# A change to a kernel

A Trainium2 kernel in raw Bass. Each change is traced through the code before it is run; then its result is given, and at the end why.

## The inputs

From the reference program:

~~~python
kernel_name = 'mk_rec_standalone_d1_rec_r8_0dc4d7'
~~~

The reference program's inputs, by name, type and shape:

~~~text
r_x_idx: int32 [2048, 26]
L0_rec_embed_table: float32 [26, 12500, 16]
L0_rec_w1_table: float32 [26, 12500]
L0_rec_w1_bias: float32 [1]
L0_rec_mlp_w1: float32 [416, 400]
L0_rec_mlp_b1: float32 [400]
L0_rec_mlp_w2: float32 [400, 400]
L0_rec_mlp_b2: float32 [400]
L0_rec_mlp_w3: float32 [400, 1]
L0_rec_mlp_b3: float32 [1]
L0_rec_cin_w0: float32 [128, 26, 26]
L0_rec_cin_w1: float32 [128, 128, 26]
L0_rec_cin_w2: float32 [128, 128, 26]
L0_rec_lin_w: float32 [384, 1]
L0_rec_lin_b: float32 [1]
~~~

## The kernel

This version passes the check below. Parts that the changes do not touch are left out, as marked.

~~~python
from contextlib import ExitStack
import numpy as np
import concourse.bass as bass
from concourse import mybir
F32 = mybir.dt.float32
F32R = mybir.dt.float32r
F16 = mybir.dt.float16
I32 = mybir.dt.int32
ALU = mybir.AluOpType
ACT = mybir.ActivationFunctionType
AX = mybir.AxisListType
P = 128
# ... lines 13 to 18 stand in the diff
PIECES = 4
EARLY = 18
# ... lines 21 to 46 stand in the diff
            for j in range(GROUPS[g]):
                a, b = sorted((first[g] + i, first[g] + j))
                row = i * GROUPS[g] + j
                if a == b:
                    to_sq[row, g, place[a, a]] = 1.0
                else:
                    to_sq[row, g, place[a, b]] = 0.5
                    to_sq[row, g, place[a, a]] = -0.5
                    to_sq[row, g, place[b, b]] = -0.5
    cross_sq = np.zeros((P, 2, P), np.float32)
    for n, (a, b) in enumerate(cross):
# ... lines 58 to 73 stand in the diff
    N, F = x_idx.shape
    R = rows.shape[1]
    D = R - 1
    V = rows.shape[0] // F
    K = cin_w0.shape[0]
    H = mlp_w1.shape[1]
    T = N // P
    HALF = F // 2
    N1, N2, N3 = GROUPS
    F2, F3 = N1, N1 + N2
    NW = sum(n * (n + 1) // 2 for n in GROUPS)
    ROW1 = NW
    NROW = NW + 1
    ORD = [N1 * N1, N2 * N2, N3 * N3]
    X12, X13, X23 = N1 * N2, N1 * N3, N2 * N3
    NX_ = X12 + X13 + X23
    WO = [0, ORD[0], ORD[0] + ORD[1]]
    XO = sum(ORD)
    LINO = XO + NX_
# ... lines 93 to 99 stand in the diff
    NPROD = NX + NU
    RING = 3
    C8 = D // 2
    STEP = 32
    LO = 2 * STEP
    HR = H - 3 * P
    REST = LO + HR + 1
    HALF_P = P // 2
# ... lines 108 to 114 stand in the diff
        def psum(name):
# ... lines 116 to 128 stand in the diff
        idx_wrap = sb("idx_wrap", [P, T, F])
        row_base = sb("row_base", [P, F], I32)
        row_ix = idx_raw
        EMB = 4
        emb = [sb(f"emb{t}", [P, F, R]) for t in range(EMB)]
        by_pos = sb("by_pos", [P, D, STEP])
        xt = [sb(f"xt{b}", [P, 2, 4, P], F32R) for b in range(2)]
        x32 = [sb(f"x32_{b}", [P, 4, P]) for b in range(2)]
        z_hi = sb("z_hi", [P, NC, BANK], F32R)
# ... lines 138 to 143 left out
        prod_sum = sums[:, 2 * BANK:3 * BANK]
        pick = sb("pick", [P, 2, sum(CK)], F32R)
        tables = sb("tables", [P, tables_np.shape[1]])
        o = P
        ident = tables[:, 0:P]
        to_sq = tables[:, o:o + 3 * P].rearrange("p (g w) -> p g w", g=3)
# ... lines 150 to 159 stand in the diff
        w0 = room_a[:, 0:F * F].rearrange("p (f g) -> p f g", g=F)
        LW = COLS * R
        w1_space = sb("w1_space", [P, 2 * LW])
        w1 = w1_space[:, 0:K * F].rearrange("p (k f) -> p k f", f=F)
        m1_space = sb("m1_space", [P, 2 * LW])
        m1_raw = m1_space[:, 0:C8 * H].rearrange("p (c h) -> p c h", h=H)
# ... lines 166 to 185 left out
        assert LINO + NCOL <= 3 * BANK
        ap_ = sums[:, 0:LINO]
        bp = sums[:, LINO:LINO + NCOL]
        y12 = m1_space[0:X12, 0:NX_]
# ... lines 190 to 207 stand in the diff
        m2_raw = sb("m2_raw", [P, 4, H])
        m2_hi = sb("m2_hi", [P, 3, H], F32R)
# ... lines 210 to 219 left out
        first = sb("first", [P, T])
# ... lines 221 to 227 left out
        yl_dram = nc.dram_tensor("yl_scratch", (F, 2 * NX_), F32).ap()
        key_dram = nc.dram_tensor("key_scratch", (T * LOOKS, P), F16).ap()
        ps_s = [psum(f"ps_s{c}") for c in range(RING)]
        ps_t = psum("ps_t")
        ps_q = [psum("ps_q0"), psum("ps_q1")]
        ps_mlp = psum("ps_mlp")
        ps_y = psum("ps_y")
# ... lines 235 to 237 left out
        m1_zeroed, const_ready, moved_zeroed = sem("m1_zeroed"), sem("const_ready"), sem("moved_zeroed")
        w2_in, w1_in, w0_in = [sem(f"w2_in{h}") for h in range(2)], [sem(f"w1_in{h}") for h in range(2)], sem("w0_in")
# ... lines 240 to 250 stand in the diff
        zt_hi_ready, zt_lo_ready = sem("zt_hi_ready"), sem("zt_lo_ready")
        m1_hi_ready, m2_hi_ready = sem("m1_hi_ready"), sem("m2_hi_ready")
        m1_lo_ready, m2_lo_ready, bias_ready = sem("m1_lo_ready"), sem("m2_lo_ready"), sem("bias_ready")
        look_zeroed, look_in, look_step = sem("look_zeroed"), [sem(f"look_in{i}") for i in range(LOOKS)], sem("look_step")
# ... lines 255 to 294 left out
        def looked_by(t):
            return min(LOOKS * t + 2, look_no(T, 0))
        LOOK_SPLIT = {3: 0, 5: 1, 7: 2, 9: 3}
        ROWS = {0: 0, 3: 1, 6: 2, 9: 3}
        KEYS = {3: 1, 6: 2, 8: 3}
        PICKED = {3: 0, 6: 1, 9: 2}
# ... lines 301 to 309 stand in the diff
            n_a, here = GROUPS[g], {"y12": y12, "y13": y13, "y23": y23}[name]
            run = n_c * n_d
            order = [[run, n_a], [n_a * run, n_b]] if ab else [[run, n_b * n_a]]
            eng.dma_start(bass.AP(y_dram[n].tensor, y_dram[n].offset, order + [[1, run]]),
                          here[:, c0:c0 + run]).then_inc(y_stored[n], 16)
        def move(eng, n):
            name, g, c0, col, ab, n_b, n_c, n_d = BLOCKS[n]
# ... lines 317 to 321 left out
        def move_lin(eng, g, col, n, row, offset, st_a):
            n_a = GROUPS[g]
            eng.dma_start(moved[0:n_a * n_a, g, LINO + col:LINO + col + n],
                          bass.AP(yl_dram.tensor, yl_dram.offset + row * 2 * NX_ + offset,
                                  [[st_a, n_a], [2 * NX_, n_a], [1, n]])).then_inc(moved_in[g], 16)
        @block.sync
        def _(sp):
# ... lines 329 to 335 left out
            for h in range(2):
                ls = slice(HALF_P * h, HALF_P * (h + 1))
                sp.dma_start(w1[0:HALF_P, ls], cin_w1[0:HALF_P, ls]).then_inc(w1_in[h], 16)
                if h == 0:
# ... lines 340 to 347 stand in the diff
            sp.wait_ge(m2_zeroed, 1)
            sp.dma_start(m2_raw[:, 0:3, :], mlp_w2[0:3 * P, :].rearrange("(c k) h -> k c h", k=P)).then_inc(m2_in, 16)
            for r in (0, 32, LO):
                sp.dma_start(m2_raw[r:r + HR, 3, :], mlp_w2[3 * P:H, :]).then_inc(m2_in, 16)
            for r in (32, LO):
                sp.dma_start(m2_raw[r + HR:r + HR + 1, 3, :], mlp_b2.rearrange("(o h) -> o h", o=1)).then_inc(m2_in, 16)
            for n, copies in enumerate((1, 1, 1, 2, 2, 3)):
                sp.wait_ge(y_copied, copies)
                leave(sp, n)
            sp.wait_ge(moved_zeroed, 1)
# ... lines 358 to 372 stand in the diff
                sp.wait_ge(moved_in[g], 16 * MOVES[g])
            sp.wait_ge(keys_stored, 16)
            for t, i0, i1 in ((FIRST_LOOK - 1, 0, AHEAD), (FIRST_LOOK, AHEAD, AHEAD + LOOKS)):
                sp.dma_start(key_first[:, i0:i1, :].rearrange("p i n -> p (i n)"),
                             key_dram[LOOKS * t:LOOKS * t + i1 - i0, :].rearrange(
                                 "r n -> (r n)").partition_broadcast(P)).then_inc(keys_first_in, 16)
            sp.wait_ge(look_zeroed, 1)
# ... lines 380 to 385 stand in the diff
                for r, r_end in ((0, 112), (112, P - 1)):
                    sp.dma_start(look_raw[i][r:r_end, :], rows[at + r * COLS:at + r_end * COLS, :].rearrange(
                        "(p c) r -> p (c r)", c=COLS)).then_inc(look_in[i], 16)
                sp.dma_start(look_raw[i][P - 1:P, 0:LAST * R], rows[at + (P - 1) * COLS:at + V, :].rearrange(
# ... lines 390 to 400 left out
        def _(pool):
            pool.iota(row_base[:], pattern=[[V, F]], base=0, channel_multiplier=0).then_inc(base_ready, 1)
            for t in range(T):
# ... lines 404 to 408 left out
                for f in [*range(F - LOOKS), *range(F - LOOKS + looks(t), F)]:
                    pool.indirect_dma_start(emb[t % EMB][:, f, :], None, rows,
                                            bass.IndirectOffsetOnAxis(row_ix[:, t, f:f + 1], 0)
                                            ).then_inc(gathered[t] if t < T - 1 or f < EARLY else gathered_late, 16)
        def within(mat, g, width):
            n, s = GROUPS[g], sum(GROUPS[:g])
            base = mat
            return bass.AP(base.tensor, base.offset + s * width + s, [list(base.ap)[0], [width, n], [1, n]])
        def across(mat, g, h, width, swapped=False):
            n, m = GROUPS[g], GROUPS[h]
# ... lines 419 to 425 stand in the diff
                act.dma_start(lin[:, c:c + 1], lin_w[c * K:(c + 1) * K, :]).then_inc(lin_in, 16)
            act.wait_ge(idx0_in, 16)
            for h in range(2):
                ls = slice(HALF_P * h, HALF_P * (h + 1))
                act.dma_start(w2[HALF_P:P, ls], cin_w2[HALF_P:P, ls]).then_inc(w2_in[h], 16)
            act.wait_ge(w2_in[0], 16 * 2)
            for h in range(2):
                ls = slice(HALF_P * h, HALF_P * (h + 1))
                act.dma_start(w1[HALF_P:P, ls], cin_w1[HALF_P:P, ls]).then_inc(w1_in[h], 16)
            act.wait_ge(lin_in, 16 * 3)
            act.activation(m_lin2[:, F:F + 1], lin[:, 1:2], ACT.Copy).then_inc(m_copied, 1)
            act.wait_ge(m_done, 1)
            act.activation(m_lin2[:, 0:F], ps_y[:, 0:F], ACT.Copy).then_inc(m_copied, 1)
# ... lines 439 to 445 stand in the diff
            for g in range(3):
                act.activation(ap_[:, WO[g]:WO[g] + ORD[g]].rearrange("p (i j) -> p i j", j=GROUPS[g]),
                               within(w0, g, F), ACT.Copy).then_inc(ap_ready, 1)
            act.wait_ge(m2_in, 16 * 6)
            act.activation(m2_hi[:], m2_raw[:, 0:3, :], ACT.Copy).then_inc(m2_hi_ready, 1)
            act.activation(m2_rest[:], m2_raw[0:REST, 3, :], ACT.Copy).then_inc(m2_hi_ready, 1)
            def sum_first(t):
                act.activation(first_all[:], emb[t % EMB][:, :, D], ACT.Copy,
                               accum_out=first[:, t:t + 1]).then_inc(row_sums, 1)
# ... lines 455 to 472 stand in the diff
                rs = slice(LO * h, LO * (h + 1))
                act.activation(xt[t % 2][rs, h], x_bank(t)[rs, :].rearrange("p (c n) -> p c n", c=4),
                               ACT.Copy).then_inc(hi_ready, 1)
            def x_full(t):
                act.wait_ge(lo_ready, x_no(t, NX))
                ps = x_bank(t)[:].rearrange("p (c n) -> p c n", c=4)
                act.activation(x32[t % 2][:], ps, ACT.Copy)
                act.activation(x_two[:], ps, ACT.Copy).then_inc(x32_ready, 1)
            def square(t, u):
                q, c = divmod(u, NC)
                ps, k = s_bank(t, u), (P, P, LIN)[c]
# ... lines 484 to 490 stand in the diff
                    act.activation(left[0:k, q % 2, :], ps[0:k, :], ACT.Square)
                act.activation(ps[0:k, :], ps[0:k, :], ACT.Square).then_inc(hi_ready, 1)
            def hidden1(t):
                act.wait_ge(h1_done, t + 1)
                if t == 0:
                    act.wait_ge(const_ready, CONSTS)
# ... lines 497 to 536 left out
            for g in range(3):
                act.activation(bp[:, WO[g]:WO[g] + ORD[g]].rearrange("p (i j) -> p i j", j=GROUPS[g]),
                               within(b_a, g, F + 1), ACT.Copy).then_inc(bp_ready, 1)
            act.activation(bp[:, LINO:NCOL], b_a[:, :, F], ACT.Copy).then_inc(bp_ready, 1)
            act.wait_ge(y_blocks, 1)
            act.activation(y12, ps_mlp[0:X12, 0:NX_], ACT.Copy).then_inc(y_copied, 1)
            act.wait_ge(y_blocks, 2)
            act.activation(y13, ps_y[0:X13, 0:X13 + X23], ACT.Copy).then_inc(y_copied, 1)
            act.activation(y23, ps_y[0:X23, X13 + X23:X13 + 2 * X23], ACT.Copy).then_inc(y_copied, 1)
            act.wait_ge(yl_block, 1)
# ... lines 547 to 553 stand in the diff
            act.wait_ge(moved_zeroed, 1)
# ... lines 555 to 564 stand in the diff
            act.wait_ge(by_row_done, 1)
            for n, k in enumerate(ORD + [F, P, NX_ - P]):
                w = NW if n == 3 else NROW
                act.activation(by_row[0:k, n, 0:w], by_row_ps(n)[0:k, 0:w], ACT.Copy).then_inc(by_row_copied, 1)
# ... lines 569 to 580 stand in the diff
            act.activation(zw_hi[:, 0, 0:NROW], ps_t[:, 0:NROW], ACT.Copy).then_inc(zw_hi_ready, 1)
# ... lines 582 to 588 left out
        def _(dve):
# ... lines 590 to 616 left out
            dve.tensor_scalar(look_step1[:], look_col[:], 1.0 / WIDE, (0.5 - WIDE / 2) / WIDE, ALU.mult,
                              ALU.add).then_inc(look_step, 1)
            dve.wait_ge(look_step, 6)
            dve.tensor_scalar(look_step2[:], look_step1[:], MAGIC, None, ALU.add).then_inc(look_step, 1)
            dve.wait_ge(look_step, 7)
            dve.tensor_scalar(look_share[:], look_step2[:], -MAGIC, None, ALU.add).then_inc(look_step, 1)
            dve.wait_ge(look_step, 8)
            dve.scalar_tensor_tensor(look_key[:], look_share[:], float(P), look_row[:], ALU.mult,
                                     ALU.add).then_inc(look_step, 1)
            dve.scalar_tensor_tensor(look_place[:], look_share[:], -float(WIDE), look_col[:], ALU.mult,
                                     ALU.add).then_inc(look_step, 1)
# ... lines 628 to 646 stand in the diff
                low = dve.tensor_tensor(m1_lo[0:LO, c], m1_raw[0:LO, 2 * c, :], m1_hi[0:LO, 2 * c, :].bitcast(F32),
                                        ALU.subtract)
            low.then_inc(m1_lo_ready, 1)
            dve.wait_ge(m1_hi_ready, 2)
            for c in range(C8 // 2):
                low = dve.tensor_tensor(m1_lo[LO:P, c], m1_raw[0:LO, 2 * c + 1, :],
                                        m1_hi[0:LO, 2 * c + 1, :].bitcast(F32), ALU.subtract)
            low.then_inc(m1_lo_ready, 1)
# ... lines 655 to 659 left out
            for c in range(3):
                low = dve.tensor_tensor(m2_lo[:, c], m2_raw[:, c, :], m2_hi[:, c].bitcast(F32), ALU.subtract)
# ... lines 662 to 667 left out
            def x_low(t, h):
                dve.wait_ge(hi_ready, x_no(t, h) + 1)
                rs, to = slice(LO * h, LO * (h + 1)), slice(LO * (1 - h), LO * (2 - h))
                dve.tensor_tensor(xt[t % 2][to, h], x_bank(t)[rs, :].rearrange("p (c n) -> p c n", c=4),
                                  xt[t % 2][rs, h].bitcast(F32), ALU.subtract).then_inc(lo_ready, 1)
            def z_low(t, u):
                k = CK[u % NC]
                dve.wait_ge(hi_ready, s_no(t, u) + 1)
                ps = s_bank(t, u)[0:k, :]
# ... lines 677 to 794 left out
            def pick_row(t, i):
# ... lines 796 to 801 left out
                dve.scalar_tensor_tensor(by_place, place.unsqueeze(2).to_broadcast([P, WIDE, R]),
                                         look_place[:, t, i:i + 1], by_place, ALU.is_equal,
                                         ALU.mult).then_inc(look_masked, 1)
                dve.wait_ge(look_masked, n + 1)
                dve.tensor_reduce(emb[t % EMB][:, F - LOOKS + i, :], by_place.rearrange("p c r -> p r c"), AX.X,
                                  ALU.add).then_inc(looked, 1)
            dve.wait_ge(b_copied, 2)
            for g, h, c, n in ACROSS:
                dve.tensor_tensor(bp[:, XO + c:XO + c + n].rearrange("p (i j) -> p i j", j=GROUPS[h]),
                                  across(b_a, g, h, F + 1), across(b_a, g, h, F + 1, True),
                                  ALU.add).then_inc(bp_ready, 1)
# ... lines 813 to 829 stand in the diff
            for c, k in ((1, P), (2, LIN)):
                dve.scalar_tensor_tensor(zw_lo[0:k, c, 0:NROW], by_row_ps(c + 3)[0:k, 0:NROW], 0.5,
# ... lines 832 to 843 stand in the diff
            dve.tensor_tensor(zw_lo[:, 0, 0:NROW], ps_t[:, 0:NROW], zw_hi[:, 0, 0:NROW].bitcast(F32),
                              ALU.subtract).then_inc(zw_lo_ready, 1)
# ... lines 846 to 870 left out
        def _(pe):
# ... lines 872 to 874 left out
            for g in range(F):
                mm = pe.matmul(ps_y[:, g:g + 1], w2[:, :, g], lin[:, 2:3], start=True, stop=True)
# ... lines 877 to 880 left out
            for f in range(F):
                c = (f % HALF) * (F + 1)
                mm = pe.matmul(ps_q[f // HALF][:, c:c + F + 1], w1[:, :, f], m_lin2[:], start=True, stop=True)
            mm.then_inc(b_done, 1)
            pe.wait_ge(tables_in, 16)
            pe.wait_ge(look_step, 10)
# ... lines 887 to 905 stand in the diff
                               swapped(ap_, c, n, m), start=True, stop=True)
            mm.then_inc(yl_block, 1)
            for g, ps in enumerate((ps_q[0], ps_q[1], ps_t)):
                ws = slice(WO[g], WO[g] + ORD[g])
# ... lines 910 to 915 stand in the diff
                t0, n0 = divmod((NU + 1) * t + n - RING, NU + 1)
                if t0 >= 0:
                    pe.wait_ge(lo_ready, NPROD * t0 + NX + n0)
            def x_all(t):
                wait_for_bank(t, 0)
                pe.wait_ge(by_pos_ready, 2 * (t + 1))
                for c in range(4):
                    mm = pe.transpose(x_bank(t)[:, c * P:(c + 1) * P],
# ... lines 924 to 935 left out
            def main(t, u):
                q, c = divmod(u, NC)
                g, k = NQ * t + q, CK[c]
                ps = ps_q[q % 2][0:NROW, :]
# ... lines 940 to 943 left out
                hi_x, lo_x = z_hi[0:k, c, :], z_lo[0:k, c, :]
                hi_w, lo_w = zw_hi[0:k, c, 0:NROW], zw_lo[0:k, c, 0:NROW]
                pe.matmul(ps, hi_w, lo_x, start=(c == 0), stop=False)
                pe.matmul(ps, lo_w, hi_x, start=False, stop=False)
                mm = pe.matmul(ps, hi_w, hi_x, start=False, stop=(c == NC - 1))
                if c == 1:
# ... lines 950 to 958 stand in the diff
                    mm.then_inc(quad_done, 1)
# ... lines 960 to 965 left out
            def sum_last():
# ... lines 967 to 970 left out
                for n, (mat, k, signal, value) in enumerate(parts):
                    pe.wait_ge(signal, value)
                    for j in range(QUAD):
                        mm = pe.matmul(ps_y[:, YCOL + t:YCOL + t + 1], mat[0:k, j * P:(j + 1) * P], ones[0:k, :],
# ... lines 975 to 986 left out
            def hidden1(t):
# ... lines 988 to 992 left out
                for c in range(C8 // 2):
                    mm = pe.matmul(ps_mlp[:, 0:H], x_two[:, c, :], m1_lo[:, c, :], start=False,
                                   stop=(c == C8 // 2 - 1))
                mm.then_inc(h1_done, 1)
            def hidden1_transposed(t):
                pe.wait_ge(h1_ready, t + 1)
                for c, k in ((0, P), (1, P), (2, P), (3, REST)):
                    mm = pe.transpose(ps_mlp[0:k, c * P:(c + 1) * P], h1[:, c * P:c * P + k], ident)
                mm.then_inc(h1t_done, 1)
            def hidden2(t):
# ... lines 1003 to 1010 left out
                mm = pe.matmul(ps_mlp[:, 0:H], h1t_rest[:], m2_rest[:], start=False, stop=True)
                mm.then_inc(h2_done, 1)
            def look_rows(t, i):
# ... lines 1014 to 1019 left out
                for j in range(SHARES):
                    ws = slice(j * WIDE * R, min((j + 1) * WIDE, COLS) * R)
                    o = ps_y[:, 0:ws.stop - ws.start]
                    pe.matmul(o, one_hot[n % 2][:, j, :], look_hi[i][:, ws], start=(j == 0), stop=False)
                    mm = pe.matmul(o, one_hot[n % 2][:, j, :], look_lo[i][:, ws], start=False, stop=(j == SHARES - 1))
                mm.then_inc(rows_out, 1)
            x_all(0)
# ... lines 1027 to 1033 stand in the diff
                    pe.matmul(o, ap_[:, col:col + k], lin[:, 0:1], start=(n % 4 == 0), stop=False)
                    pe.matmul(o, ident[0:k, 0:k], fm[0:k, j:j + 1], start=False, stop=False)
            pe.wait_ge(m1_hi_ready, 2)
            keep_warm(ps_s[2], WARM)
            for g in range(3):
                pe.wait_ge(total_ready, g + 1)
                for n, col, k in (blocks[0], blocks[3], blocks[2], blocks[1], blocks[5], blocks[4]):
                    mm = pe.matmul(by_row_ps(n)[0:k, 0:NW], total[0:ORD[g], g, col:col + k], to_sq[0:ORD[g], g, 0:NW],
# ... lines 1042 to 1054 stand in the diff
            pe.matmul(za, cross_sq[:, 0, :], by_row[:, 4, 0:NROW], start=False, stop=False)
            pe.matmul(za, cross_sq[0:NX_ - P, 1, :], by_row[0:NX_ - P, 5, 0:NROW], start=False,
# ... lines 1057 to 1063 stand in the diff
                    more = after is not None and after < T - 1
                    if more and u == 11:
# ... lines 1066 to 1100 left out
    emb = np.ascontiguousarray(inputs["L0_rec_embed_table"])
    first = np.ascontiguousarray(inputs["L0_rec_w1_table"])
# ... lines 1103 to 1114 left out
~~~

## The check

Each version is built for the chip and then run in the instruction-level simulator with its race detector on. The run must end, and the outputs must be finite and agree with the reference within bounds. A version can fail by a data race, a semaphore race, a deadlock, NaN or inf, wrong values, a read of memory that it has not written, or a refusal by the build. The simulator fills memory that was never written with NaN and refuses most reads of bytes that still belong to an earlier tile.

## Change 1, to the kernel above

~~~diff
--- before.py
+++ after.py
@@ -13,6 +13,7 @@
 BANK = 512
 QUAD = BANK // P
 GROUPS = (9, 9, 8)
+RUN, SHIFT, RUNS = 10, 8, 3
 LOOKS = 4
 FIRST_LOOK = 2
 AHEAD = 2
@@ -21,26 +22,30 @@
 COLS = 98
 WIDE = 26
 SHARES = 4
+def place_of(f):
+    return f + (RUN - SHIFT) * (0 if f < RUN else 1 if f < SHIFT + RUN else 2)
+def field_at(c):
+    return SHIFT * (c // RUN) + c % RUN
 def look_tables():
     rows = np.arange(P)[:, None] + P * np.arange(SHARES)[None, :]
     return rows.astype(np.float32), np.broadcast_to(np.arange(WIDE, dtype=np.float32), (P, WIDE))
-def pair_tables(f_all, step, low, lin_row):
+def pair_tables(step, low, lin_row):
     first = [sum(GROUPS[:g]) for g in range(3)]
     within = [(first[g] + i, first[g] + j) for g in range(3) for i in range(GROUPS[g]) for j in range(i, GROUPS[g])]
-    cross = [(first[g] + i, first[h] + j) for g, h in ((0, 1), (0, 2), (1, 2))
+    cross = [(first[g] + i, first[h] + j) for g, h in ((0, 2), (1, 2), (0, 1))
              for i in range(GROUPS[g]) for j in range(GROUPS[h])]
     nw = len(within)
     place = {p: n for n, p in enumerate(within)}
-    columns = within + [None, cross[-1]] + cross[:-1] + [(x,) for x in range(f_all)]
+    one = RUNS * RUN
+    pairs = [tuple(place_of(x) for x in pair) for pair in within + cross[-1:] + cross[:-1]]
+    columns = pairs[:nw] + [(one,)] + pairs[nw:] + [(c,) for c in range(one)] + [()] * (step - one)
     pick = np.zeros((P, 2, len(columns)), np.float32)
     for e in range(2):
         for c, pair in enumerate(columns):
-            if pair is None:
-                pick[f_all, e, c] = pick[low + f_all, e, c] = 1.0
-            else:
-                for x in pair:
-                    pick[step * e + x, e, c] = 1.0
-                    pick[low + step * e + x, e, c] = 1.0
+            for x in pair:
+                r = x if x == one else step * e + x
+                pick[r, e, c] = 1.0
+                pick[low + r, e, c] = 1.0
     to_sq = np.zeros((P, 3, P), np.float32)
     for g in range(3):
         for i in range(GROUPS[g]):
@@ -58,16 +63,20 @@
         for x in (a, b):
             cross_sq[n % P, n // P, place[x, x]] = -0.5
     cross_sq[(len(cross) - 1) % P, 1, P - 1] = 0.5
-    put = np.zeros((P, lin_row + f_all), np.float32)
-    for x in range(f_all):
-        put[x, lin_row + x] = 1.0
+    put = np.zeros((P, lin_row + step), np.float32)
+    for x in range(sum(GROUPS)):
+        put[x, lin_row + place_of(x)] = 1.0
     fm = np.zeros((P, 5), np.float32)
     for g in range(3):
         n = GROUPS[g]
         fm[0:n * n, g] = 0.5 * (1.0 - np.eye(n)).reshape(-1)
     fm[:, 3] = 1.0
     fm[0:len(cross) - P, 4] = 1.0
-    flat = [np.eye(P, dtype=np.float32), to_sq, cross_sq, put, fm, *look_tables()]
+    own = np.zeros((P, 2 * GROUPS[0]), np.float32)
+    b0, b1, n1, n2, n3 = RUN - GROUPS[0], SHIFT * (RUNS - 1) - GROUPS[0], *GROUPS
+    own[0:n1 * n3, n1:n1 + n2] = 1.0
+    own[n1 * n3 + b0 * n3:n1 * n3 + b1 * n3, 0:n1] = 1.0
+    flat = [np.eye(P, dtype=np.float32), to_sq, cross_sq, put, fm, own, *look_tables()]
     return pick.reshape(P, -1), np.concatenate([x.reshape(P, -1) for x in flat], axis=1)
 def deepfm_cin_kernel(nc, x_idx, rows, w1_bias, mlp_w1, mlp_b1, mlp_w2, mlp_b2, mlp_w3, mlp_b3,
                       cin_w0, cin_w1, cin_w2, lin_w, lin_b, out):
@@ -93,7 +102,9 @@
     NCOL = LINO + F
     NC = 3
     LIN = 96
-    CK = [P, P, LIN + F]
+    CK = [P, P, P]
+    ONE = RUNS * RUN
+    O13, O23, O12 = 0, X13, X13 + X23
     NQ = 4
     NU = NQ * NC
     NX = 2
@@ -108,7 +119,7 @@
     LAST = V - COLS * (P - 1)
     YCOL = BANK - T
     assert COLS * P >= V > COLS * (P - 1) and WIDE * SHARES >= COLS and WIDE * R <= YCOL and K * F <= 2 * COLS * R
-    assert K == P and F < STEP and 2 * LO == P and STEP * 3 + F <= NROW < P and NX_ - P - 1 == LIN and D == 16 and N % P == 0 and F == sum(GROUPS) and X12 <= P
+    assert K == P and F < STEP and 2 * LO == P and ONE < STEP and STEP * 3 + ONE < NROW < P and LIN == 3 * STEP and NX_ - P - 1 == LIN and D == 16 and N % P == 0 and F == sum(GROUPS) and X12 <= P
     with ExitStack() as ctx:
         def sb(name, shape, dt=F32):
             return ctx.enter_context(nc.sbuf_tensor(name, shape, dt))
@@ -116,13 +127,13 @@
             return ctx.enter_context(nc.psum_tensor(name, [P, BANK], F32))
         def sem(name):
             return ctx.enter_context(nc.semaphore(name))
-        BLOCKS = (("y12", 0, 0, WO[1], True, N2, N1, N2),
-                  ("y12", 0, X12, XO + X12 + X13, True, N2, N1, N3),
-                  ("y12", 1, X12 + X13, XO + X12, False, N1, N2, N3),
+        BLOCKS = (("y12", 0, O12, WO[1], True, N2, N1, N2),
+                  ("y12", 0, O13, XO + O23, True, N2, N1, N3),
+                  ("y12", 1, O23, XO + O13, False, N1, N2, N3),
                   ("y13", 0, 0, WO[2], True, N3, N1, N3),
-                  ("y13", 2, X13, XO, False, N1, N3, N2),
+                  ("y13", 2, X13, XO + O12, False, N1, N3, N2),
                   ("y23", 1, 0, WO[2], True, N3, N2, N3))
-        pick_np, tables_np = pair_tables(F, STEP, LO, LIN)
+        pick_np, tables_np = pair_tables(STEP, LO, LIN)
         pick_dram = nc.inline_tensor(pick_np, name="pick_table").ap()
         tables_dram = nc.inline_tensor(tables_np, name="weight_tables").ap()
         idx_raw = sb("idx_raw", [P, T, F], I32)
@@ -150,10 +161,12 @@
         o += 3 * P
         cross_sq = tables[:, o:o + 2 * P].rearrange("p (c w) -> p c w", c=2)
         o += 2 * P
-        put = tables[:, o:o + LIN + F]
-        o += LIN + F
+        put = tables[:, o:o + P]
+        o += P
         fm = tables[:, o:o + 5]
         o += 5
+        own_place = tables[:, o:o + F3]
+        o += F3
         share_row = tables[:, o:o + SHARES]
         o += SHARES
         place = tables[:, o:o + WIDE]
@@ -190,18 +203,18 @@
         y13 = m1_space[0:X13, NX_:NX_ + X13 + X23]
         y23 = m1_space[0:X23, NX_ + X13 + X23:NX_ + X13 + 2 * X23]
         yl = m1_space[0:F, LW:LW + 2 * NX_]
-        t_moved = sb("t_moved", [X12, 2, N3])
-        t_own = sb("t_own", [X12, N3])
-        t_part = sb("t_part", [X12, N3])
-        t_pad = sb("t_pad", [X12, LIN + F])
+        t_moved = sb("t_moved", [P, 2, F3])
+        t_own = sb("t_own", [P, F3])
+        t_part = sb("t_part", [P, F3])
+        t_sum = sb("t_sum", [P, F3])
+        t_high = sb("t_high", [P, N1], F32R)
         w2_space = w2[:].rearrange("p k f -> p (k f)")
         moved = w2_space[:, 0:3 * NCOL].rearrange("p (g c) -> p g c", g=3)
         total = w2_space[:, 3 * NCOL:6 * NCOL].rearrange("p (g c) -> p g c", g=3)
         by_row = sb("by_row", [P, 6, P])
         zw_hi = sb("zw_hi", [P, NC, P], F32R)
         zw_lo = sb("zw_lo", [P, NC, P], F32R)
-        zt_hi = sb("zt_hi", [P, 3 * STEP + P], F32R)
-        zt_lo = sb("zt_lo", [P, 3 * STEP + P], F32R)
+        zt = sb("zt", [P, LIN + P], F32R)
         m1_hi = sb("m1_hi", [P, C8, H], F32R)
         m1_lo = sb("m1_lo", [P, C8 // 2, H], F32R)
         x_two = sb("x_two", [P, 4, P], F32R)
@@ -240,11 +253,10 @@
         lin_in, m1_in, m2_in, small_in = sem("lin_in"), sem("m1_in"), sem("m2_in"), sem("small_in")
         m_done, m_copied, b_done, b_copied = sem("m_done"), sem("m_copied"), sem("b_done"), sem("b_copied")
         ap_ready, bp_ready = sem("ap_ready"), sem("bp_ready")
-        t_copied = sem("t_copied")
         y_blocks, yl_block, s_blocks = sem("y_blocks"), sem("yl_block"), sem("s_blocks")
         y_copied, y_stored = sem("y_copied"), [sem(f"y_stored{n}") for n in range(7)]
         moved_in, t_in = [sem(f"moved_in{g}") for g in range(3)], sem("t_in")
-        t_step, total_ready = sem("t_step"), sem("total_ready")
+        t_turned, t_step, total_ready = sem("t_turned"), sem("t_step"), sem("total_ready")
         by_row_done, by_row_copied = sem("by_row_done"), sem("by_row_copied")
         za_done, zlin_done = sem("za_done"), sem("zlin_done")
         zw_hi_ready, zw_lo_ready = sem("zw_hi_ready"), sem("zw_lo_ready")
@@ -301,9 +313,16 @@
         ROWS_0 = {5: 0, 7: 1, 9: 2, 11: 3}
         KEYS_0 = {3: 0, 5: 1, 7: 2, 9: 3}
         PICKED_0 = {7: 0, 9: 1, 11: 2}
-        CONSTS = 10
+        CONSTS = 8
+        EARLY_AT, LATE_AT = place_of(EARLY), place_of(F - LOOKS)
         WARM, WARM_FIRST = 8, 4
         MOVES = [3 + 2, 2 + 2, 1 + 2]
+        B0, B1 = RUN - N1, SHIFT * (RUNS - 1) - F2
+        ROWS_AC, ROWS_BC = slice(0, X13), slice(X13 + B0 * N3, X13 + B1 * N3)
+        assert ROWS_BC.stop <= P
+        T_HIGH = ((F2, RUN), (RUN, F3))
+        T_TWICE = tuple((f0, RUN * (f0 // SHIFT) + f0 % SHIFT, n) for f0, n in ((F2, 1), (2 * SHIFT, F3 - 2 * SHIFT)))
+        RANGES = ((0, RUN), (RUN, SHIFT + RUN), (SHIFT + RUN, F))
         block = ctx.enter_context(nc.Block())
         def leave(eng, n):
             name, g, c0, col, ab, n_b, n_c, n_d = BLOCKS[n]
@@ -340,8 +359,10 @@
                     sp.wait_ge(m1_zeroed, 1)
                     by_step = mlp_w1.rearrange("(c e k) h -> e k c h", e=2, k=F)
                     for e in range(2):
-                        sp.dma_start(m1_raw[STEP * e:STEP * e + F, :, :], by_step[e]).then_inc(m1_in, 16)
-                    sp.dma_start(m1_raw[F:F + 1, C8 - 2, :], mlp_b1.rearrange("(o h) -> o h", o=1)).then_inc(m1_in, 16)
+                        for f0, f1 in RANGES:
+                            r = STEP * e + place_of(f0)
+                            sp.dma_start(m1_raw[r:r + f1 - f0, :, :], by_step[e, f0:f1]).then_inc(m1_in, 16)
+                    sp.dma_start(m1_raw[ONE:ONE + 1, C8 - 2, :], mlp_b1.rearrange("(o h) -> o h", o=1)).then_inc(m1_in, 16)
             sp.dma_start(w0, cin_w0).then_inc(w0_in, 16)
             sp.dma_start(tables[:], tables_dram).then_inc(tables_in, 16)
             sp.dma_start(pick[:].rearrange("p e c -> p (e c)").bitcast(F32), pick_dram).then_inc(pick_in, 16)
@@ -358,15 +379,18 @@
             move(sp, 0)
             move(sp, 1)
             sp.wait_ge(y_stored[6], 16)
-            move_lin(sp, 0, F2, N2, 0, 0, N2)
-            move_lin(sp, 0, F3, N3, 0, X12, N3)
+            move_lin(sp, 0, F2, N2, 0, O12, N2)
+            move_lin(sp, 0, F3, N3, 0, O13, N3)
             move(sp, 2)
             move(sp, 4)
             W = 2 * NX_
-            sp.dma_start(t_moved[:, 0, :], bass.AP(yl_dram.tensor, yl_dram.offset + F2 * W + X12,
-                                                   [[N3, N1], [W, N2], [1, N3]])).then_inc(t_in, 16)
-            sp.dma_start(t_moved[:, 1, :], bass.AP(yl_dram.tensor, yl_dram.offset + X12 + X13,
-                                                   [[W, N1], [N3, N2], [1, N3]])).then_inc(t_in, 16)
+            for rs, cs, term, row, offset, steps in (
+                    (ROWS_AC, slice(F2, F3), 0, 0, NX_ + O23, [[W, N1], [N2, N3], [1, N2]]),
+                    (ROWS_AC, slice(F2, F3), 1, F3, O12, [[N2, N1], [W, N3], [1, N2]]),
+                    (ROWS_BC, slice(0, N1), 0, F2 + B0, NX_ + O13, [[W, B1 - B0], [N1, N3], [1, N1]]),
+                    (ROWS_BC, slice(0, N1), 1, F3, NX_ + O12 + B0 * N1, [[N1, B1 - B0], [W, N3], [1, N1]])):
+                sp.dma_start(t_moved[rs, term, cs],
+                             bass.AP(yl_dram.tensor, yl_dram.offset + row * W + offset, steps)).then_inc(t_in, 16)
             sp.wait_ge(keys_copied, 1)
             sp.dma_start(key_dram, key_t[:]).then_inc(keys_stored, 16)
             for g in range(3):
@@ -380,6 +404,7 @@
             for i in range(LOOKS):
                 if i == 2:
                     sp.wait_ge(look_zeroed, 2)
+                    sp.wait_ge(t_turned, 1)
                     for n in range(3, 6):
                         sp.wait_ge(y_stored[n], 16)
                 at = (F - LOOKS + i) * V
@@ -419,7 +444,7 @@
             s, r = sum(GROUPS[:g]), sum(GROUPS[:h])
             off, st = (r * width + s, [[1, n], [width, m]]) if swapped else (s * width + r, [[width, n], [1, m]])
             return bass.AP(mat.tensor, mat.offset + off, [list(mat.ap)[0]] + st)
-        ACROSS = ((0, 1, 0, X12), (0, 2, X12, X13), (1, 2, X12 + X13, X23))
+        ACROSS = ((0, 1, O12, X12), (0, 2, O13, X13), (1, 2, O23, X23))
         @block.scalar
         def _(act):
             for c in (2, 1, 0):
@@ -439,7 +464,7 @@
             act.dma_start(w3_all[:], mlp_w3.rearrange("h o -> (o h)").partition_broadcast(P)).then_inc(small_in, 16)
             for c, v in enumerate((w1_bias, mlp_b3, lin_b)):
                 act.dma_start(bias3[:, c:c + 1], v.partition_broadcast(P)).then_inc(small_in, 16)
-            act.wait_ge(m1_in, 16 * 3)
+            act.wait_ge(m1_in, 16 * (2 * len(RANGES) + 1))
             act.activation(m1_hi[0:LO], m1_raw[0:LO], ACT.Copy).then_inc(m1_hi_ready, 1)
             act.activation(m1_hi[LO:P], m1_raw[0:LO], ACT.Copy).then_inc(m1_hi_ready, 1)
             act.wait_ge(w0_in, 16)
@@ -455,18 +480,23 @@
             def copy_last_early():
                 act.wait_ge(gathered[T - 1], 16 * EARLY)
                 act.wait_ge(looked, look_no(T - 1, LOOKS))
-                for fs in (slice(0, EARLY), slice(F - LOOKS, F)):
-                    act.activation(by_pos[:, :, fs], emb[(T - 1) % EMB][:, fs, 0:D].rearrange("p f d -> p d f"), ACT.Copy)
+                for c0, c1 in ((0, RUN), (RUN, 2 * RUN), (2 * RUN, EARLY_AT), (LATE_AT, ONE)):
+                    fs = slice(field_at(c0), field_at(c0) + c1 - c0)
+                    act.activation(by_pos[:, :, c0:c1], emb[(T - 1) % EMB][:, fs, 0:D].rearrange("p f d -> p d f"),
+                                   ACT.Copy)
             def copy_last_late():
                 fs = slice(EARLY, F - LOOKS)
                 act.wait_ge(gathered_late, 16 * (F - LOOKS - EARLY))
-                act.activation(by_pos[:, :, fs], emb[(T - 1) % EMB][:, fs, 0:D].rearrange("p f d -> p d f"),
+                act.activation(by_pos[:, :, EARLY_AT:LATE_AT], emb[(T - 1) % EMB][:, fs, 0:D].rearrange("p f d -> p d f"),
                                ACT.Copy).then_inc(by_pos_ready, 2)
             def copy_by_position(t):
                 act.wait_ge(gathered[t], 16 * (F - looks(t)))
                 if looks(t):
                     act.wait_ge(looked, look_no(t, looks(t)))
-                act.activation(by_pos[:, :, 0:F], emb[t % EMB][:, :, 0:D].rearrange("p f d -> p d f"),
+                rows_t = emb[t % EMB][:]
+                act.activation(by_pos[:, :, 0:ONE].rearrange("p d (g c) -> p d g c", c=RUN),
+                               bass.AP(rows_t.tensor, rows_t.offset,
+                                       [list(rows_t.ap)[0], [1, D], [SHIFT * R, RUNS], [R, RUN]]),
                                ACT.Copy).then_inc(by_pos_ready, 2)
             def x_high(t, h):
                 act.wait_ge(filled, x_no(t, NX))
@@ -484,7 +514,7 @@
                 act.wait_ge(filled, s_no(t, u) + 1)
                 act.activation(z_hi[0:k, c, :], ps[0:k, :], ACT.Square)
                 if c == 2:
-                    act.activation(z_hi[LIN:LIN + F, c, :], ps[LIN:LIN + F, :], ACT.Copy)
+                    act.activation(z_hi[LIN:P, c, :], ps[LIN:P, :], ACT.Copy)
                 if c == 0 and not (t == T - 1 and u == 0):
                     if NQ * t + q >= 2:
                         act.wait_ge(prod_ready, NQ * t + q - 1)
@@ -547,7 +577,6 @@
             act.activation(yl, ps_s[2][0:F, 0:2 * NX_], ACT.Copy).then_inc(y_copied, 1)
             act.wait_ge(y_copied, 4)
             act.dma_start(yl_dram, yl).then_inc(y_stored[6], 16)
-            act.activation(t_own[:], ps_y[0:X12, BANK - N3:BANK], ACT.Copy).then_inc(t_copied, 1)
             act.wait_ge(keys_out, 1)
             act.activation(key_t[:], ps_s[0][0:T * LOOKS, 0:P], ACT.Copy).then_inc(keys_copied, 1)
             copy_by_position(0)
@@ -555,10 +584,10 @@
             move(act, 3)
             move(act, 5)
             act.wait_ge(y_stored[6], 16)
-            move_lin(act, 1, 0, N1, F2, NX_, N1)
-            move_lin(act, 1, F3, N3, F2, X12 + X13, N3)
-            move_lin(act, 2, 0, N1, F3, NX_ + X12, N1)
-            move_lin(act, 2, F2, N2, F3, NX_ + X12 + X13, N2)
+            move_lin(act, 1, 0, N1, F2, NX_ + O12, N1)
+            move_lin(act, 1, F3, N3, F2, O23, N3)
+            move_lin(act, 2, 0, N1, F3, NX_ + O13, N1)
+            move_lin(act, 2, F2, N2, F3, NX_ + O23, N2)
             x_high(0, 0)
             x_high(0, 1)
             x_full(0)
@@ -569,12 +598,14 @@
             for c, k in ((1, P), (2, LIN)):
                 act.activation(zw_hi[0:k, c, 0:NROW], by_row_ps(c + 3)[0:k, 0:NROW], ACT.Copy,
                                scale=0.5).then_inc(zw_hi_ready, 1)
-            act.wait_ge(t_step, 2)
+            act.wait_ge(t_step, 3)
             act.wait_ge(const_ready, CONSTS)
-            act.activation(zt_hi[0:X12, 3 * STEP + F3:3 * STEP + F], t_pad[:, LIN + F3:LIN + F], ACT.Copy,
-                           scale=0.5).then_inc(zt_hi_ready, 1)
+            for f0, f1 in T_HIGH:
+                c = LIN + place_of(f0)
+                act.activation(zt[:, c:c + f1 - f0], t_sum[:, f0:f1], ACT.Copy, scale=0.5)
+            act.activation(t_high[:], t_sum[:, 0:N1], ACT.Copy, scale=0.5).then_inc(zt_hi_ready, 1)
             act.wait_ge(zlin_done, 1)
-            act.activation(zw_hi[LIN:LIN + F, 2, 0:NW], ps_q[0][LIN:LIN + F, 0:NW], ACT.Copy).then_inc(zw_hi_ready, 1)
+            act.activation(zw_hi[LIN:P, 2, 0:NW], ps_q[0][LIN:P, 0:NW], ACT.Copy).then_inc(zw_hi_ready, 1)
             square(0, 0)
             square(0, 1)
             act.wait_ge(za_done, 1)
@@ -628,19 +659,18 @@
             dve.memset(m1_raw[0:LO], 0.0).then_inc(m1_zeroed, 1)
             dve.memset(m2_raw[0:96, 3, :], 0.0).then_inc(m2_zeroed, 1)
             dve.memset(ones[:], 1.0).then_inc(const_ready, 1)
-            dve.memset(by_pos[:, :, F:F + 1], 1.0).then_inc(const_ready, 1)
-            dve.memset(by_pos[:, :, F + 1:STEP], 0.0).then_inc(const_ready, 1)
+            dve.memset(by_pos[:, :, ONE:ONE + 1], 1.0).then_inc(const_ready, 1)
+            dve.memset(by_pos[:, :, ONE + 1:STEP], 0.0).then_inc(const_ready, 1)
             dve.memset(h1[:, 3 * P + HR:], 0.0).then_inc(h1_zeroed, 1)
             dve.wait_ge(h1_zeroed, 1)
             for r in (32, LO):
                 c = 3 * P + r + HR
                 dve.memset(h1[:, c:c + 1], 1.0).then_inc(const_ready, 1)
-            dve.memset(t_pad[:], 0.0).then_inc(const_ready, 1)
             dve.memset(zw_hi[:].bitcast(F32), 0.0).then_inc(const_ready, 1)
-            dve.memset(zt_hi[:].bitcast(F32), 0.0).then_inc(const_ready, 1)
+            dve.memset(zt[:].bitcast(F32), 0.0).then_inc(const_ready, 1)
             dve.memset(zw_lo[:].bitcast(F32), 0.0).then_inc(const_ready, 1)
-            dve.memset(zt_lo[:].bitcast(F32), 0.0).then_inc(const_ready, 1)
             dve.wait_ge(m_done, 1)
+            dve.memset(t_moved[:], 0.0)
             dve.memset(moved, 0.0).then_inc(moved_zeroed, 1)
             dve.wait_ge(m1_hi_ready, 1)
             for c in range(C8 // 2):
@@ -813,17 +843,18 @@
             for space in (w1_space, m1_space):
                 dve.memset(space[96:P, :].rearrange("p (i w) -> p i w", w=LW)[:, :, LAST * R:LW],
                            0.0).then_inc(look_zeroed, 1)
+            dve.wait_ge(t_turned, 1)
+            dve.tensor_tensor(t_own[:], ps_s[1][:, 0:F3], own_place, ALU.mult).then_inc(t_step, 1)
             dve.wait_ge(s_blocks, 1)
             for g, ps in enumerate((ps_q[0], ps_q[1], ps_t)):
                 dve.wait_ge(moved_in[g], 16 * MOVES[g])
                 dve.tensor_tensor(total[0:ORD[g], g, :], ps[0:ORD[g], 0:NCOL], moved[0:ORD[g], g, :],
                                   ALU.add).then_inc(total_ready, 1)
-            dve.wait_ge(t_copied, 1)
-            dve.wait_ge(t_in, 16 * 2)
+            dve.wait_ge(t_in, 16 * 4)
+            dve.wait_ge(t_step, 1)
             dve.tensor_tensor(t_part[:], t_own[:], t_moved[:, 0, :], ALU.add).then_inc(t_step, 1)
-            dve.wait_ge(t_step, 1)
-            dve.wait_ge(const_ready, CONSTS)
-            dve.tensor_tensor(t_pad[:, LIN + F3:LIN + F], t_part[:], t_moved[:, 1, :], ALU.add).then_inc(t_step, 1)
+            dve.wait_ge(t_step, 2)
+            dve.tensor_tensor(t_sum[:], t_part[:], t_moved[:, 1, :], ALU.add).then_inc(t_step, 1)
             x_low(0, 0)
             x_low(0, 1)
             dve.wait_ge(zw_hi_ready, 2)
@@ -832,12 +863,15 @@
                                          zw_hi[0:k, c, 0:NROW].bitcast(F32), ALU.mult,
                                          ALU.subtract).then_inc(zw_lo_ready, 1)
             dve.wait_ge(zt_hi_ready, 1)
-            dve.scalar_tensor_tensor(zt_lo[0:X12, 3 * STEP + F3:3 * STEP + F], t_pad[:, LIN + F3:LIN + F], 0.5,
-                                     zt_hi[0:X12, 3 * STEP + F3:3 * STEP + F].bitcast(F32), ALU.mult,
+            for f0, c, n in T_TWICE:
+                high = LIN + place_of(f0)
+                dve.scalar_tensor_tensor(zt[:, LIN + c:LIN + c + n], t_sum[:, f0:f0 + n], 0.5,
+                                         zt[:, high:high + n].bitcast(F32), ALU.mult, ALU.subtract)
+            dve.scalar_tensor_tensor(zt[:, LIN:LIN + N1], t_sum[:, 0:N1], 0.5, t_high[:].bitcast(F32), ALU.mult,
                                      ALU.subtract).then_inc(zt_lo_ready, 1)
             dve.wait_ge(zw_hi_ready, 3)
-            dve.tensor_tensor(zw_lo[LIN:LIN + F, 2, 0:NW], ps_q[0][LIN:LIN + F, 0:NW],
-                              zw_hi[LIN:LIN + F, 2, 0:NW].bitcast(F32), ALU.subtract).then_inc(zw_lo_ready, 1)
+            dve.tensor_tensor(zw_lo[LIN:P, 2, 0:NW], ps_q[0][LIN:P, 0:NW],
+                              zw_hi[LIN:P, 2, 0:NW].bitcast(F32), ALU.subtract).then_inc(zw_lo_ready, 1)
             z_low(0, 0)
             z_low(0, 1)
             dve.wait_ge(zw_hi_ready, 4)
@@ -887,19 +921,19 @@
             pe.transpose(ps_s[0][0:T * LOOKS, 0:P], look_key[:].rearrange("p t i -> p (t i)"), ident).then_inc(keys_out, 1)
             pe.wait_ge(ap_ready, 6)
             pe.wait_ge(bp_ready, 7)
-            X1, X2, X3, XE = XO, XO + X12, XO + X12 + X13, XO + NX_
+            X1, X2, X3, XE = XO + O12, XO + O13, XO + O23, XO + NX_
             def swapped(mat, c, n, m):
                 return mat[:, c:c + n * m].rearrange("p (a b) -> p b a", b=m)
-            pe.matmul(ps_mlp[0:X12, 0:NX_], ap_[:, X1:X2], bp[:, X1:XE], start=True, stop=False)
-            pe.matmul(ps_mlp[0:X12, X12:NX_], bp[:, X1:X2], ap_[:, X2:XE], start=False, stop=True).then_inc(y_blocks, 1)
-            pe.matmul(ps_y[0:X13, 0:X13], ap_[:, X2:X3], bp[:, X2:X3], start=True, stop=True)
+            p12, p13, p23 = slice(X1, X1 + X12), slice(X2, X2 + X13), slice(X3, X3 + X23)
+            pe.matmul(ps_mlp[0:X12, 0:NX_], ap_[:, p12], bp[:, XO:XE], start=True, stop=False)
+            pe.matmul(ps_mlp[0:X12, 0:O12], bp[:, p12], ap_[:, XO:X1], start=False, stop=True).then_inc(y_blocks, 1)
+            pe.matmul(ps_y[0:X13, 0:X13], ap_[:, p13], bp[:, p13], start=True, stop=True)
             y13_23 = ps_y[0:X13, X13:X13 + X23].rearrange("p (d b) -> p d b", b=N2)
-            pe.matmul(y13_23, ap_[:, X2:X3], swapped(bp, X3, N2, N3), start=True, stop=False)
-            pe.matmul(y13_23, bp[:, X2:X3], swapped(ap_, X3, N2, N3), start=False, stop=True)
-            pe.matmul(ps_y[0:X23, X13 + X23:X13 + 2 * X23], ap_[:, X3:XE], bp[:, X3:XE], start=True, stop=True)
-            pe.matmul(ps_y[0:X12, BANK - N3:BANK], ap_[:, X1:X2], bp[:, LINO + F3:NCOL],
+            pe.matmul(y13_23, ap_[:, p13], swapped(bp, X3, N2, N3), start=True, stop=False)
+            pe.matmul(y13_23, bp[:, p13], swapped(ap_, X3, N2, N3), start=False, stop=True)
+            pe.matmul(ps_y[0:X23, X13 + X23:X13 + 2 * X23], ap_[:, p23], bp[:, p23],
                       start=True, stop=True).then_inc(y_blocks, 1)
-            pe.matmul(ps_s[2][0:F, 0:NX_], bp[:, LINO:NCOL], ap_[:, X1:XE], start=True, stop=True)
+            pe.matmul(ps_s[2][0:F, 0:NX_], bp[:, LINO:NCOL], ap_[:, XO:XE], start=True, stop=True)
             for c, n, m in ((X1, N1, N2), (X2, N1, N3), (X3, N2, N3)):
                 o = NX_ + c - XO
                 mm = pe.matmul(ps_s[2][0:F, o:o + n * m].rearrange("p (b a) -> p b a", a=n), bp[:, LINO:NCOL],
@@ -910,6 +944,8 @@
                 pe.matmul(ps[0:ORD[g], 0:NCOL], ap_[:, ws], bp[:], start=True, stop=False)
                 mm = pe.matmul(ps[0:ORD[g], XO:LINO], bp[:, ws], ap_[:, XO:LINO], start=False, stop=True)
             mm.then_inc(s_blocks, 1)
+            pe.wait_ge(y_copied, 4)
+            pe.transpose(ps_s[1][:, 0:F], yl[:, 0:P], ident[0:F, 0:F]).then_inc(t_turned, 1)
             pe.wait_ge(keys_copied, 1)
             pe.wait_ge(const_ready, CONSTS)
             def wait_for_bank(t, n):
@@ -950,9 +986,8 @@
                     if q == 0 and t:
                         pe.wait_ge(tri_added, t)
                     w = slice(STEP * (3 - q), STEP * (3 - q) + P)
-                    pe.matmul(ps_t[:], zt_hi[:, w], lo_x, start=(q == 0), stop=False)
-                    pe.matmul(ps_t[:], zt_lo[:, w], hi_x, start=False, stop=False)
-                    mt = pe.matmul(ps_t[:], zt_hi[:, w], hi_x, start=False, stop=(q == NQ - 1))
+                    pe.matmul(ps_t[:], zt[:, w], lo_x, start=(q == 0), stop=False)
+                    mt = pe.matmul(ps_t[:], zt[:, w], hi_x, start=False, stop=(q == NQ - 1))
                     if q == NQ - 1:
                         mt.then_inc(third_done, 1)
                 if c == NC - 1:
@@ -1027,7 +1062,6 @@
             blocks = [(0, WO[0], ORD[0]), (1, WO[1], ORD[1]), (2, WO[2], ORD[2]), (3, LINO, F),
                       (4, XO, P), (5, XO + P, NX_ - P)]
             pe.wait_ge(y_copied, 4)
-            pe.wait_ge(t_copied, 1)
             for n, col, k in blocks:
                 if n != 3:
                     o, j = by_row_ps(n)[0:k, ROW1:NROW], n if n < 3 else n - 1
@@ -1042,13 +1076,16 @@
                                    start=False, stop=(g == 2 and n in (1, 4)))
             mm.then_inc(by_row_done, 1)
             pe.wait_ge(pick_in, 16)
+            pe.wait_ge(t_step, 1)
             for u in range(NC):
                 picked(0, u)
             pe.wait_ge(by_row_copied, 6)
-            pe.wait_ge(t_step, 2)
-            zlin = ps_q[0][0:LIN + F, 0:NW]
+            pe.wait_ge(zt_lo_ready, 1)
+            zlin = ps_q[0][:, 0:NW]
             pe.matmul(zlin, put[0:F, :], by_row[0:F, 3, 0:NW], start=True, stop=False)
-            pe.matmul(zlin, t_pad[:], cross_sq[0:X12, 0, 0:NW], start=False, stop=True).then_inc(zlin_done, 1)
+            for n in range(2):
+                mm = pe.matmul(zlin, zt[:, 0:P].bitcast(F32), cross_sq[:, 0, 0:NW], start=False, stop=(n == 1))
+            mm.then_inc(zlin_done, 1)
             za = ps_t[:, 0:NROW]
             for g in range(3):
                 pe.matmul(za, to_sq[0:ORD[g], g, :], by_row[0:ORD[g], g, 0:NROW], start=(g == 0), stop=False)
@@ -1057,7 +1094,6 @@
                       stop=True).then_inc(za_done, 1)
             keep_warm(ps_mlp, WARM_FIRST)
             pe.wait_ge(zw_lo_ready, 4)
-            pe.wait_ge(zt_lo_ready, 1)
             for t in range(T):
                 after = t + 1 if t + 1 < T else None
                 for u in range(NU):
~~~

### Trace

1. The hunks in order.
 - Constants RUN, SHIFT, RUNS, `place_of`, `field_at`.
 - `pair_tables`: cross order (0,2),(1,2),(0,1), columns by position, wider `put`, new `own`.
 - CK, ONE, O13/O23/O12, asserts, BLOCKS, table slices.
 - t_* buffers; `zt` replaces zt_hi/zt_lo; sem t_turned replaces t_copied; CONSTS 8.
 - m1_raw loads by range; t_moved loads, four of them; a t_turned wait before look_raw[2].
 - ACT: m1_in count, by_pos copies, z_hi rows 96..127, T_HIGH, t_high.
 - DVE: memsets, t_own, t_part, t_sum, T_TWICE lows.
 - PE: reordered y matmuls, a transpose into ps_s[1], two zt matmuls, zlin from zt.

2. Positions. `place_of` gives 0..9 for fields 0..9, 12..19 for 10..17, and 22..29 for 18..25. `field_at` gives fields 8..17 at 10..19 and 16..25 at 20..29. Fields 8, 9, 16, 17 therefore stand twice. ONE = 30 and 31 is zero. Does `by_pos` get every column? The AP `[1, D], [SHIFT * R, RUNS], [R, RUN]` reads field 8g+c, at most 25; the memsets fill 30 and 31. For the last tile, positions 0..9, 10..19, 20..21 and 26..29 read fields 0..9, 8..17, 16..17 and 22..25. The late copy fills 22..25 from fields 18..21. Only fields below 18 and the looked-up ones are read early, matching the two waits.

3. Could duplicates count twice in the MLP? m1_raw rows are 0..9, 12..19, 22..29, plus 32 for e=1; the duplicate rows keep the zero of `dve.memset(m1_raw[0:LO], 0.0)`. The bias goes to row 30, where by_pos is 1. There are 2·3+1 = 7 DMAs, matching `16 * (2 * len(RANGES) + 1)`.

4. Columns: 126 within + 1 + 1 + 224 cross + 30 + 2 = 384 = 3·128. Chunk 0 holds within, one, cross[224]. Chunk 1 holds cross 0..127. Chunk 2 holds cross 128..223, then positions at 96..125 and two zeros. The asserts hold: 96+30 = 126 < 127, and 225−129 = 96. `put` is 128 wide in both the table and the slice; `own` is 18 wide and F3 = 18, and the flat order agrees with the offsets. z_hi[LIN:P] is written for all 32 rows, so the full k of 128 has no unwritten rows.

5. Cross order on PE. O13=0, O23=72, O12=144; X1 starts at XO+144. `bp[:, p12], ap_[:, XO:X1]` covers 144 columns into `ps_mlp[0:X12, 0:O12]`, so the O12 block is not doubled. BLOCKS destinations follow: y12 at O13 goes to XO+O23, y12 at O23 to XO+O13, and y13's second part to XO+O12. `move_lin` offsets use the same names. y_blocks still has two increments, the second now on the y23 matmul.

6. Third-order weights. B0=1 and B1=7, so ROWS_AC = 0..71 and ROWS_BC = 80..127, b fields 10..15. Does the transpose give the right own term? `yl[:, 0:P]` holds X13 (72 columns) then 56 of X23, so ps_s[1] row (a,c), column f=9..17 is yl[b,(a,c)], and row (b,c), column 0..8 is yl[a,(b,c)]. `own` keeps exactly these.

7. The four loads. AC term 0: row a, NX_+72 + c·9+b, the swapped (b,c) block. AC term 1: row 18+c, 144 + a·9+b. BC term 0: row 10+b', NX_ + c·9+a. BC term 1: row 18+c, NX_+144+9 + b'·9+a. Each matches the layout `"p (b a)"` of yl or its unswapped half. Destinations have 72×9 and 48×9 elements; sources 9·8·9 and 6·8·9. Four increments give 64, the DVE wait. The rest of t_moved is zeroed on DVE before `moved_zeroed`, which sp awaits before these loads.

8. Is one zt equivalent to the old high and low pair? High goes to positions 9 and 12..19. Lows of fields 9, 16, 17 go to their duplicates 11, 20, 21. Lows of fields 10..15 sit in BC rows at columns 0..8, multiplying x_b·x_c by x_a. That needs the same rounded T on both paths. AC adds yl_b + yl_a + yl_c; BC adds yl_a + yl_b + yl_c. The first sum commutes, so the bits should agree given equal matmul values; any mismatch would be a small rounding residue. BC rows are zero in columns 9..17 and AC rows zero in 0..8, so no term repeats. `w` puts 96+pos at 32q+pos, as needed.

9. Square correction. zt holds T/2 where t_pad held T; `for n in range(2)` restores the factor. cross_sq chunk 0 covers cross 0..127, zt's rows. zlin rows 0..95 are zero and row 96+pos feeds zw[LIN:P].

10. ps_s[1]: transpose, then DVE after t_turned. Can PE write the bank during that read? The ring's second entry, picked(0,0), comes after `pe.wait_ge(t_step, 1)`, which the t_own read increments. The printed keep_warm before it uses ps_s[2]. by_row results are still to be copied when picked runs, so they cannot sit in the ring banks; its code is left out.

11. yl: PE reads it after y_copied 4. Its partitions 0..25 are overwritten by look_raw[2] or [3]; sp now waits t_turned as well as y_stored[6]. The DVE memset touches rows 96..127 only. own_place reaches DVE through PE's `tables_in` wait and t_turned.

12. Counts. CONSTS: ones, two by_pos, two h1, zw_hi, zt, zw_lo = 8. t_step goes 1 own, 2 part, 3 sum, waited before each dependent read. ACT's high writes precede the increment on t_high in a strict FIFO queue, as the Trainium skill states for ScalarE. DVE waits zt_hi_ready; its lows end with zt_lo_ready, which PE awaits before reading zt. Removing t_copied leaves ps_y safe: its remaining ACT reads are within y_copied 4.

13. A cycle? PE at zlin needs DVE's low, which needs ACT's zt_hi, which needs t_step 3 and by_row_done; none needs zlin. DVE's x_low(0) needs x_high(0), which ACT issues before t_step 3. sp's t_turned needs only y_copied 4. There is no cycle.

14. Operands: ps_s[1] with an SBUF table starts at partition 0 on VectorE; rows 96..127 start on a quadrant. The zlin operands are all fp32 through the bitcast. Space shrinks, since t_pad goes and the two zt become one.

15. No fault remains. The riskiest new access is the ps_s[1] transpose in the ring, closed by `pe.wait_ge(t_step, 1)` before picked. The forecast is a pass.

Verdict before the run: it passes the check (chance of passing: 87 in 100).

### Result

The version passed the check. It also gave the right result on a Trainium2 chip.

## Why change 1 passed

A near version failed with a data race:

~~~text
RaceCondition: Single-core race (core 0)
WRITE(m1_space) without proper synchronization with prior op READ(m1_space) which is PE instruction #70, but this WRITE is only synchronized with PE instructions through #63. The current op is SDMA packets on HWDGE queue of SP (qSPDynamicHW) engines 0,1,2,3,4,5,6,7,8,9,10,11,12,13,14,15 (#50 on engine 0).
Prior Instruction I-4129 :  PE Matmult wait:S[y_copied]>=4 out=[dt.float32@ps_s1_set:[[512, 128], [1, 26]]] in=[dt.float32@tables_set:[[949, 26], [1, 26]], dt.float32@m1_space_set+1666:[[3332, 26], [1, 128]]] start_tensor_calc=True stop_tensor_calc=True is_transpose=True tile_size=(32, 128) tile_position=(0, 0)  update:S[t_turned]++1
[cut]
~~~

From that version to this one:

~~~diff
--- before.py
+++ after.py
@@ -405,4 +405,5 @@
                 if i == 2:
                     sp.wait_ge(look_zeroed, 2)
+                    sp.wait_ge(t_turned, 1)
                     for n in range(3, 6):
                         sp.wait_ge(y_stored[n], 16)
~~~

The change adds a second kind of reader to `yl`: `pe.transpose(ps_s[1][:, 0:F], yl[:, 0:P], ident[0:F, 0:F])`. Before it, `yl` was only sent out by DMA, and `sp.wait_ge(y_stored[6], 16)` ordered that read before the later loads.

`yl` is `m1_space[0:F, LW:LW + 2 * NX_]`, with LW = 98·17 = 1666. The look loads on SP reuse `m1_space`. In front of the third load the older waits are `look_zeroed` at 2 and `y_stored[3]` to `y_stored[5]`. None of these, nor `y_stored[6]`, says that PE has read `yl`. DVE raises `look_zeroed` before its own `dve.wait_ge(t_turned, 1)`, so that count cannot carry the order.

The near version lacks only `sp.wait_ge(t_turned, 1)`. Its message names the pair: an SP DMA write to `m1_space`, synchronized with PE through #63, against PE #70. That is I-4129, a transpose reading `m1_space_set+1666` over 26 partitions and 128 columns and updating `t_turned`. The offset, shape and semaphore match the new line.

The deciding rule comes from the code and the message: a DMA that reuses memory must be ordered, here by a wait, after the completion of every compute engine's earlier reads of it. `t_turned` is raised by the transpose itself, the completion signal that the Trainium skill's PSUM page asks for.

The trace in hindsight. The forecast was right. Step 11 decided it: it names the overwrite of `yl` by the look loads and the added `t_turned` wait, the line the near version lacks. The last step ranked the `ps_s[1]` transpose bank as riskiest instead. 

Steps 10 and 11 rested on left-out lines: `picked`, the `by_row_ps` banks and the definition of `look_raw`. The message confirms that an SP load writes `m1_space` where `yl` lies. The passing run settles step 8's doubt to within the check's bounds and step 10's bank doubt for the simulator. The chip's right result is for the run made there.

To carry over. When a change gives another engine a read of a buffer that a later DMA reuses, check that the DMA's issuer waits on that new reader's completion, since waits covering the older readers may not reach it.
